# Transformer layer with sign-weight attention and integer-quantised SiLU-gated feed-forward network

A Trainium2 kernel in raw Bass, and a series of changes to it. Each change is traced through the code, then its result is given.

The kernel normalises the hidden states, forms queries, keys and values from weight signs and magnitudes, runs attention over 32 units, and then runs the gated feed-forward network in two halves, one for each batch entry. Before and while attention runs, the feed-forward weights are prepared in DRAM: SP or GpSimd presets a tile of `wscr` with negated zero points, and GpSimd adds the integer weights with an accumulating DMA. In the feed-forward part SP streams weight blocks into the four-slot `ring`, PE multiplies them, ScalarE and VectorE scale the PSUM banks, and GpSimd splits each hidden tile into high and low halves in `hT`. After the matmuls of a half, PE transposes the sums and the residual rows are added before SP stores them. All order between engines and DMAs comes from explicit semaphore counts.

## The inputs

The reference program's inputs, by name, type and shape:

~~~text
L0_attn_hidden_states: float32 [2, 1024, 1024]
L0_attn_q_weight: float32 [1024, 1024]
L0_attn_q_scale: float32 [1024]
L0_attn_k_weight: float32 [256, 1024]
L0_attn_k_scale: float32 [256]
L0_attn_v_weight: float32 [256, 1024]
L0_attn_v_scale: float32 [256]
L0_attn_o_weight: float32 [1024, 1024]
L0_attn_o_scale: float32 [1024]
L0_ffn_gate_w: int32 [1024, 3584]
L0_ffn_gate_z: int32 [8, 3584]
L0_ffn_gate_s: float32 [8, 3584]
L0_ffn_up_w: int32 [1024, 3584]
L0_ffn_up_z: int32 [8, 3584]
L0_ffn_up_s: float32 [8, 3584]
L0_ffn_down_w: int32 [3584, 1024]
L0_ffn_down_z: int32 [28, 1024]
L0_ffn_down_s: float32 [28, 1024]
~~~

## The kernel

This version passes the check below. Parts that the changes do not touch are left out, as marked.

~~~python
import concourse.bass as bass
from concourse import mybir
from contextlib import ExitStack
P = 128
T, H = 2048, 1024
S = 1024
KT = H // P
I = 3584
IT = I // P
PAIRS = IT // 2
D = 32
FQ, FK = 8, 2
NC = T // 512
NX = T // P
EPS = 1e-5
FMAX = 3.4028234663852886e38
XS = 256.0
QB = 4096.0
MU = 16384.0
UNITS, STEPS = 32, 512
LEAD = 25
TILES = 3 * IT
HALVES = 2
RING = 4
FLOOR = 2.0 ** -60
FIRST_WEIGHTS = 28
ADD_BEHIND = {4 + (9 * m + 1) // 2: FIRST_WEIGHTS + m for m in range(TILES - FIRST_WEIGHTS)}
RMAX = bass.bass_isa.ReduceOp.max
def round_of(u, kt):
    return 8 * u + kt
def duo_of(u, j, hp):
    return 8 * u + 2 * j + hp
EARLY_ROWS = [(2, p, h) for p in (10, 11) for h in range(2)] + [(3, p, h) for p in range(9) for h in range(2)] + [(3, p, 0) for p in range(9, 12)]
EARLY = len(EARLY_ROWS)
def early_row(c, p, h):
    return [EARLY_ROWS.index((c, p, h))] if (c, p, h) in EARLY_ROWS else []
def prob_slot(e):
    return (e + 2) % 8
def by_vector(u, hp):
    return u == UNITS - 1 and hp == 1
OUTPUTS = 2 * 2 * FQ
WO_GROUPS = ((0, 2), (2, 5), (5, 8))
def wo_group(k):
    return [a <= k < b for a, b in WO_GROUPS].index(True)
GU_VISITS = 8 * IT
DN_VISITS = 2 * 2 * IT
HALF_VISITS = GU_VISITS + DN_VISITS
TURNS = (1, 2)
def gu_visit(hf, t, g):
    return HALF_VISITS * hf + 16 * (t // 2) + 2 * g + t % 2
def dn_visit(hf, oh, it, s):
    return HALF_VISITS * hf + GU_VISITS + 2 * IT * oh + 2 * it + s
DN_BLOCKS = 2 * (IT // 4)
HALF_BLOCKS = IT + DN_BLOCKS
def gu_block(hf, t):
    return HALF_BLOCKS * hf + t
def dn_block(hf, oh, q):
    return HALF_BLOCKS * hf + IT + (IT // 4) * oh + q
def block_visit(k):
    hf, j = k // HALF_BLOCKS, k % HALF_BLOCKS
    if j < IT:
        return gu_visit(hf, j, KT - 1)
    oh, q = (j - IT) // (IT // 4), (j - IT) % (IT // 4)
    return dn_visit(hf, oh, 4 * q + 3, 1)
class Tally:
    def __init__(self, sem):
        self.sem, self.base, self.n = sem, 0, 0
    def inc(self, ins):
        self.n += 1
        return ins.then_inc(self.sem, 1)
    def value(self):
        return self.base + self.n
    def enter(self, start, i, per):
        self.base, self.n = start + i * per, 0
    def leave(self, total):
        self.base, self.n = 0, total
def layer_kernel(nc, x, wq, sq, wk, sk, wv, sv, wo, so, gw, gz, gs, uw, uz, us, dw, dz, ds, out, zscr, wscr, yscr, kscr, vscr, rscr):
    f32, f16, i32 = mybir.dt.float32, mybir.dt.float16, mybir.dt.int32
    ALU = mybir.AluOpType
    ACT = mybir.ActivationFunctionType
    AX = mybir.AxisListType.X
    add, sub, mult, amin, amax, iseq = ALU.add, ALU.subtract, ALU.mult, ALU.min, ALU.max, ALU.is_equal
    ctx = ExitStack()
    with ctx:
        def sb(name, shape, dt=f32):
            return ctx.enter_context(nc.sbuf_tensor(name, shape, dt))
        def sem(name):
            return ctx.enter_context(nc.semaphore(name))
        xT = sb("xT", [P, 2, 2, KT, S], f16)
        zone = sb("zone", [P, 139 * 256])
        zone_a = zone[:, 0:64 * 256]
        zone_b = zone[:, 64 * 256:139 * 256]
        def view(zone, kb, words, dt=f32):
            v = zone[:, kb * 256:kb * 256 + words]
            return v if dt == f32 else v.bitcast(dt)
        x_all = view(zone_a, 0, 16384).rearrange("p (b n c) -> p b n c", b=2, n=16)
        def x_tile(i):
            c, j = i // 4, i % 4
            return x_all[:, c // 2, 4 * j:4 * j + 4, 256 * (c % 2):256 * (c % 2) + 256]
        def quarters(v):
            return v.rearrange("p (n c) -> p n c", n=4)
# ... lines 102 to 109 left out
        def output(p):
            return rv2[:, p, :] if p < 2 else outs[:, p % 3, :]
# ... lines 112 to 135 left out
        snat_d = snat[64:64 + IT, :]
        hT = view(zone, 0, 28672, f16).rearrange("p (t h c) -> p t h c", t=IT, h=2)
        ring = view(zone, 112, 4096, f16).rearrange("p (n c) -> p n c", n=RING)
        sil = view(zone, 128, 2048).rearrange("p (n c) -> p n c", n=2)
        def x_half(hf):
            return xT[:, hf].rearrange("p h k t -> p (h k t)").bitcast(f32)
        znat = x_half(1)[0:IT, 0:3072].bitcast(i32)
        zf16 = x_half(1)[0:IT, 3072:4608].bitcast(f16)
        def sums(hf, oh):
            return x_half(hf)[:, 4096 * oh:4096 * oh + 4096].rearrange("p (o c) -> p o c", o=4)
        def rows(hf, n):
            if hf == 0:
                return view(zone, 96 + 8 * (n % 2), 2048).rearrange("p (b c) -> p b c", b=4)
            return x_half(0)[:, 2048 * n:2048 * n + 2048].rearrange("p (b c) -> p b c", b=4)
        id32 = sb("id32", [P, P])
        id16 = sb("id16", [P, P], f16)
        zone_c = sb("zone_c", [P, 768])
        bn = zone_c[:, 0:NX * 12].rearrange("p (n c) -> p n c", n=NX)
        mask = zone_c[:, 256:768]
        mrow = zone_c[0:16, 0:256].bitcast(f16).rearrange("p (n h c) -> p n h c", n=2, h=2)
        tab = zone_c[:, 0:IT * 16].rearrange("p (t m g) -> p t m g", t=IT, m=2)
        dtab = zone_c[:, IT * 16:IT * 24].rearrange("p (t o) -> p t o", t=IT)
        cmx = zone_c[:, IT * 24:IT * 26].rearrange("p (t m) -> p t m", t=IT)
        sm = sb("sm", [P, 274])
        def cols(a, n):
            return sm[:, a:a + n]
        ssum, spar, cc = cols(0, 20), cols(20, 20), cols(40, 20)
        mv = cols(60, 32).rearrange("p (n c) -> p n c", n=NX)
        ve, sd_, rs, t4 = cols(92, 4), cols(96, 4), cols(100, 4), cols(104, 4)
        fl, mark = cols(108, NX), cols(124, NX)
        cm, cmr, fac, gam = cols(140, 3), cols(143, 3), cols(146, 3), cols(149, 1)
        pmx, pmr, pmr2 = (cols(190 + 28 * j, 28) for j in range(3))
# ... lines 168 to 174 left out
        ps = ctx.enter_context(nc.psum_tensor("ps", [P, 8, 512], f32))
        def bank16(b):
            return ps[:, b, :].bitcast(f16)
        def turn_bank(i):
            return 2 if i in (1, 3) else 6
        def output_bank(n):
            return n % 4 if n < 12 else n % 6 if n < 36 else 3 + n % 3 if n < 46 else 6 + n % 2
        def output_before(n):
            same = [m for m in range(n) if output_bank(m) == output_bank(n)]
            return same[-1] if same else None
        def attention_bank(n):
            return n % 2 if n < 16 else 6 + n % 2
        names = """x_first0 x_first1 x_first2 x_first3 x_in1 x_in2 x_in3 w_in0 w_in1 w_in2 w_in3 w_in4 w_in5 w_in6 w_in7 par_in snat_in znat_in z_out ident sgn_done abs_done wT_pe wT_out wTv_out
            stat_ok std_ok norm_ok xc_ok h_ok l_ok xh_pe xl_pe xh_out xl_out xlv_out snat_pe z_ok cmx_ok cmt_pe dg_ok pmr_pe pmr_ok
            cm_ok cmr_ok fac_ok chain
            qkv_pe y_ok mask_ok r_ok h2_ok lq_ok v_pe v_out
            kv_out q_in0 q_in1 q_in2 m_in0 m_in1 m_in2 k_in0 k_in1 v_in0 v_in1 const_ok
            s_pe max_ok top_ok m_pe mrow_ok sumv_ok tab_ok st_pe exp_ok pv_pe dn_pe sum_ok ev_ok evd_ok
            dc_in0 dc_in1 rc_ok rs_out rb_in0 rb_in1 mu_ok oh_ok ol_ok
            first0 first1 first2 first3 preset0 preset1 preset2 preset3 weights0 weights1 weights2 weights3 wgu_in0 wgu_in1 wd_in evb_ok
            wo_in0 wo_in1 wo_in2 wo_in3 wosgn_ok woabs_ok woT_pe woT_out co_ok o_pe yo_ok ro_ok acc_ok
            y_out0 y_out1 y_out2 y_out3 wr_in0 wr_in1 wr_in2 wr_in3
            first_pe second_pe act_ok dve_ok hi_ok lo_ok add_ok y_in0 y_in1 y_in2 y_in3 xr_in0 xr_in1 turn_pe turn_ok out_ok""".split()
        s = {n: sem(n) for n in names}
        WSRC = [(wq, i * P) for i in range(FQ)] + [(wk, i * P) for i in range(FK)] + [(wv, i * P) for i in range(FK)]
        NW = len(WSRC)
        QKV = [10, 11] + list(range(10))
        def channels(c, p):
            return QKV[p] if c < NC - 1 else ([10, 11, 8, 9] + list(range(8)))[p]
        def wait_sum(engine, u, j, hp):
            if by_vector(u, hp):
                engine.wait_ge(s["sumv_ok"], j + 1)
            elif u == UNITS - 1:
                engine.wait_ge(s["sum_ok"], duo_of(u, 0, 0) + j + 1)
            else:
                engine.wait_ge(s["sum_ok"], duo_of(u, j, hp) + 1)
        def by_dve(k):
            return k % 2 == 1 and k >= 7
        def wait_weights(engine, k):
            if by_dve(k):
                engine.wait_ge(s["wTv_out"], (k - 5) // 2)
            else:
                engine.wait_ge(s["wT_out"], k + 1 if k < 7 else k // 2 + 4)
        def wait_low_parts(engine, n):
            engine.wait_ge(s["xlv_out"], min(n, 2) if n < 4 else 3)
            if n >= 3:
                engine.wait_ge(s["xl_out"], 1 if n < 5 else n - 3)
        block = ctx.enter_context(nc.Block())
        @block.sync
        def _(sp):
            def load_x(c):
                for i in range(4 * c, 4 * c + 4):
                    b, r0 = i // 8, (i % 8) * P
                    sp.dma_start(x_tile(i), quarters(x[b, r0:r0 + P, :])).then_inc(s[f"x_in{c}" if c else f"x_first{i}"], 16)
# ... lines 229 to 259 left out
            def load_k(g):
                for part, to in ((0, 0), (0, 32), (1, 64)):
                    sp.dma_start(kst[to:to + 32, g % 2, :], kscr[g // 4, part, 32 * (g % 4):32 * (g % 4) + 32, :]
                                 ).then_inc(s[f"k_in{g % 2}"], 16)
            def load_v(g):
                sp.dma_start(vst[:, g % 2, :, :].rearrange("p k d -> p (k d)"), vscr[g, :, :]).then_inc(s[f"v_in{g % 2}"], 16)
            def load_m(u):
                sp.wait_ge(s["mrow_ok"], u + 1)
                for part in range(2):
                    sp.dma_start(qst[u % 3][96 + part:97 + part, :, :].rearrange("a h (q c) -> a (h q) c", q=4),
                                 mrow[:, u % 2, part, :]).then_inc(s[f"m_in{u % 3}"], 16)
            def store_kv(b):
                sp.dma_start(kscr[2 * b:2 * b + 2].rearrange("n h p c -> p n h c"), kz[:, 2 * b:2 * b + 2, :, :]
                             ).then_inc(s["kv_out"], 16)
                sp.dma_start(vscr[8 * b:8 * b + 8].rearrange("g p c -> p g c"),
                             vz[:, 8 * b:8 * b + 8, :, :].rearrange("p g k d -> p g (k d)")).then_inc(s["kv_out"], 16)
# ... lines 276 to 281 left out
            def store_inverse(u):
                sp.wait_ge(s["rc_ok"], u + 1)
                sp.dma_start(rscr[u, :].rearrange("(p i) -> p i", i=16), dcp[:, u % 2, :]).then_inc(s["rs_out"], 16)
            def spread_inverse(u):
                sp.wait_ge(s["rs_out"], 16 * (u + 1))
                for h in range(4):
                    sp.dma_start(den[32 * h:32 * h + 32, u % 2, :], rscr[u, 512 * h:512 * h + 512].partition_broadcast(32)
                                 ).then_inc(s[f"rb_in{u % 2}"], 16)
# ... lines 290 to 303 left out
            sp.wait_ge(s["v_out"], 8)
            store_kv(1)
            def load_tables():
                sp.wait_ge(s["st_pe"], 32 * (UNITS - 2))
                sp.dma_start(snat_g, gs.rearrange("g (t c) -> t g c", c=P)).then_inc(s["snat_in"], 16)
                sp.dma_start(snat_u, us.rearrange("g (t c) -> t g c", c=P)).then_inc(s["snat_in"], 16)
                sp.dma_start(snat_d, ds).then_inc(s["snat_in"], 16)
            def load_wo(i):
                if i >= 4:
                    sp.wait_ge(s["wosgn_ok"], i - 3)
                    sp.wait_ge(s["woabs_ok"], i - 3)
                sp.dma_start(woraw[i], wo[i * P:(i + 1) * P, :]).then_inc(s[f"wo_in{i % 4}"], 16)
            def preset_weights(n):
                t, m = n // 3, n % 3
                if n >= 4:
                    sp.wait_ge(s[f"weights{n % 4}"], 16 * (n // 4))
                sp.dma_start(wscr[t, m, :, :], zscr[t, m, :].partition_broadcast(P)).then_inc(s[f"preset{n % 4}"], 16)
            sp.wait_ge(s["z_out"], 16)
            for e in range(STEPS):
                u, k = e // 16, e % 16
                if e % 9 == 0 and FIRST_WEIGHTS + e // 9 < TILES:
                    preset_weights(FIRST_WEIGHTS + e // 9)
                if u % 2 == 0 and k == 2 and u + 2 < UNITS:
                    if u:
                        sp.wait_ge(s["pv_pe"], round_of(u, 0))
                    load_v(u // 2 + 1)
                if k == 7 and u:
                    compact_sums(u - 1)
                if k == 8 and u + 1 < UNITS:
                    load_m(u + 1)
# ... lines 334 to 345 left out
                    load_q(u + 3)
                    if u % 2 == 1:
                        load_k(u // 2 + 2)
            def load_block(k):
                hf, j, buf = k // HALF_BLOCKS, k % HALF_BLOCKS, k % RING
                if j < IT:
                    src = wscr[j, 0:2, :, :].rearrange("m p c -> p m c")
                    dst = ring[:, buf, :].rearrange("p (m c) -> p m c", m=2)
                else:
                    oh, q = (j - IT) // (IT // 4), (j - IT) % (IT // 4)
                    src = wscr[4 * q:4 * q + 4, 2, :, 512 * oh:512 * oh + 512].rearrange("t p c -> p t c")
                    dst = ring[:, buf, :].rearrange("p (t c) -> p t c", t=4)
                if k >= RING:
                    sp.wait_ge(s["second_pe"], block_visit(k - RING) + 1)
                sp.dma_start(dst, src).then_inc(s[f"wr_in{buf}"], 16)
            def store_y(n):
                ot, b, s2 = n % 16 // 2, n // 16, n % 2
                sp.wait_ge(s["acc_ok"], n + 1)
                sp.dma_start(yscr[ot, :, b * S + s2 * 512:b * S + s2 * 512 + 512], ro[:, n % 4, :]).then_inc(s[f"y_out{n % 4}"], 16)
            def load_sums(hf, oh):
                src = yscr[4 * oh:4 * oh + 4, :, hf * S:(hf + 1) * S].rearrange("o p c -> p o c")
                sp.dma_start(sums(hf, oh), src).then_inc(s[f"y_in{2 * hf + oh}"], 16)
            def rows_of(of, hf, n):
                oh, th = n // 2, n % 2
                return of[hf, 512 * th:512 * th + 512, 512 * oh:512 * oh + 512].rearrange("(b p) c -> p b c", p=P)
            def load_rows(hf, n):
                sp.dma_start(rows(hf, n), rows_of(x, hf, n)).then_inc(s[f"xr_in{n % 2}"], 16)
            def store_rows(hf, n):
                sp.wait_ge(s["turn_ok"], 4 * (4 * hf + n) + 4)
                sp.dma_start(rows_of(out, hf, n), rows(hf, n)).then_inc(s["out_ok"], 16)
            def store_blocks(n):
                for b in range(4):
                    sp.wait_ge(s["turn_ok"], 4 * (4 + n) + b + 1)
                    sp.dma_start(rows_of(out, 1, n)[:, b, :], rows(1, n)[:, b, :]).then_inc(s["out_ok"], 16)
            sp.wait_ge(s["pv_pe"], round_of(UNITS - 1, 5) + 1)
            wait_sum(sp, UNITS - 1, 2, 1)
            load_wo(2)
            sp.wait_ge(s["pv_pe"], round_of(UNITS - 1, 6) + 1)
            wait_sum(sp, UNITS - 1, 3, 0)
            load_wo(3)
            wait_sum(sp, UNITS - 1, 3, 1)
            load_wo(4)
            sp.wait_ge(s["wosgn_ok"], 2)
            sp.wait_ge(s["woabs_ok"], 2)
            load_wo(5)
            for n in range(OUTPUTS):
                if n == 1:
                    compact_sums(UNITS - 1)
                elif n == 2:
                    store_inverse(UNITS - 1)
                elif n == 4:
                    spread_inverse(UNITS - 1)
                elif n == 3:
                    sp.wait_ge(s["wosgn_ok"], 3)
                    sp.wait_ge(s["woabs_ok"], 3)
                    load_wo(6)
                elif n == 5:
                    sp.wait_ge(s["dn_pe"], 4 * UNITS)
                    load_wo(7)
                elif n == 12:
                    for j in range(4):
                        sp.wait_ge(s[f"weights{j}"], 16 * (TILES // 4))
                    sp.wait_ge(s["wosgn_ok"], 5)
                    sp.wait_ge(s["woabs_ok"], 5)
                    load_block(0)
                    load_block(1)
                elif n == 18:
                    sp.wait_ge(s["ol_ok"], UNITS)
                    load_block(2)
                    load_block(3)
                store_y(n)
            for j in range(4):
                sp.wait_ge(s[f"y_out{j}"], 16 * (OUTPUTS // 4))
            for k in range(RING, gu_block(0, IT - 1) + 1):
                load_block(k)
            for k in range(dn_block(0, 0, 0), dn_block(0, 0, 0) + RING):
# ... lines 422 to 426 left out
            def turn_rows(j, n):
                sp.wait_ge(s["second_pe"], dn_visit(0, 1, IT - 1, 1) + 1)
                load_rows(0, n)
                load_rows(0, n + 1)
# ... lines 431 to 433 left out
                store_rows(0, n + 1)
                sp.wait_ge(s["out_ok"], 16 * (n + 2))
            turn_rows(TURNS[0], 0)
            turn_rows(TURNS[1], 2)
            for k in range(gu_block(1, 8), dn_block(1, 0, 0) + RING):
                load_block(k)
# ... lines 440 to 445 left out
            for n in range(4):
                store_blocks(n)
            sp.wait_ge(s["out_ok"], 16 * (4 + 16))
        @block.gpsimd
        def _(pool):
            nc.gpsimd.memset(id32[:], 0.0).then_inc(s["ident"], 1)
            nc.gpsimd.memset(id16[:], 0.0).then_inc(s["ident"], 1)
            pool.wait_ge(s["ident"], 2)
            for m in (id32, id16):
                nc.gpsimd.affine_select(out=m[:], in_=m[:], compare_op=ALU.not_equal, fill=1.0, base=0,
                                        pattern=[[-1, P]], channel_multiplier=1).then_inc(s["ident"], 1)
            pool.wait_ge(s["cm_ok"], 1)
            nc.gpsimd.partition_all_reduce(cmr, cm, P, RMAX).then_inc(s["cmr_ok"], 1)
            def add_weights(n):
                t, m = n // 3, n % 3
                if n < FIRST_WEIGHTS:
                    pool.wait_ge(s[f"first{n % 4}"], 16 * (n // 4 + 1))
                else:
                    pool.wait_ge(s[f"preset{n % 4}"], 16 * ((n - FIRST_WEIGHTS) // 4 + 1))
                if m < 2:
                    src = (gw, uw)[m].rearrange("(g p) i -> p g i", p=P)[:, :, t * P:(t + 1) * P]
                    dst = wscr[t, m, :, :].rearrange("p (g c) -> p g c", g=KT)
                else:
                    src, dst = dw[t * P:(t + 1) * P, :], wscr[t, m, :, :]
                nc.gpsimd.dma_start(dst, src, accum_op=add, max_dma_last_dim=4096).then_inc(s[f"weights{n % 4}"], 16)
            def preset_first(n):
                t, m = n // 3, n % 3
                nc.gpsimd.dma_start(wscr[t, m, :, :], zscr[t, m, :].partition_broadcast(P)).then_inc(s[f"first{n % 4}"], 16)
            pool.wait_ge(s["z_out"], 16)
            for n in range(4):
                preset_first(n)
            for n in range(FIRST_WEIGHTS):
                if n >= 4:
                    pool.wait_ge(s[f"weights{n % 4}"], 16 * (n // 4))
                add_weights(n)
                if n + 4 < FIRST_WEIGHTS:
                    preset_first(n + 4)
            pool.wait_ge(s["kv_out"], 32)
            nc.gpsimd.memset(kst[96:98, :, :], MU).then_inc(s["const_ok"], 1)
            pool.wait_ge(s["const_ok"], 1)
            nc.gpsimd.memset(ones, 1.0).then_inc(s["const_ok"], 1)
            def add_pair(u, j, hp):
                n, e = duo_of(u, j, hp), 16 * u + 4 * j + hp
                pool.wait_ge(s["exp_ok"], 2 * (e + 3))
                if n == 2:
                    pool.wait_ge(s["kv_out"], 64)
                if n >= 3:
                    pool.wait_ge(s["dn_pe"], (n - 3) // 2 + 1)
                nc.gpsimd.tensor_tensor(duo[n % 3], prob[:, prob_slot(e), :], prob[:, prob_slot(e + 2), :], add).then_inc(s["sum_ok"], 1)
            def divide(u):
                pool.wait_ge(s[f"rb_in{u % 2}"], 64 * (u // 2 + 1))
                nc.gpsimd.tensor_tensor(num[:, u % 2, :], num[:, u % 2, :], den[:, u % 2, :], mult).then_inc(s["mu_ok"], 1)
            def tail_of(u):
                pool.wait_ge(s["oh_ok"], u + 1)
                c0 = 512 * (u % 2)
                nc.gpsimd.tensor_tensor(qz[:, u // 2, 1, c0:c0 + 512], num[:, u % 2, :], qz[:, u // 2, 0, c0:c0 + 512], sub
                                        ).then_inc(s["ol_ok"], 1)
            for u in range(UNITS):
                for j in range(4):
                    for hp in range(2):
                        if not by_vector(u, hp):
                            add_pair(u, j, hp)
                        n = duo_of(u, j, hp)
                        if n in ADD_BEHIND:
                            add_weights(ADD_BEHIND[n])
                    if u >= 2 and j == 0:
                        divide(u - 2)
                    if u >= 2 and j == 2:
                        tail_of(u - 2)
            for u in range(UNITS - 2, UNITS):
                divide(u)
                tail_of(u)
            for j in range(4):
                pool.wait_ge(s[f"y_out{j}"], 16 * (OUTPUTS // 4))
            def split_hidden(hf, t):
                n = IT * hf + t
                pool.wait_ge(s["dve_ok"], gu_visit(hf, t, KT - 1) + 1)
                nc.gpsimd.tensor_copy(hT[:, t, 0, :], sil[:, t % 2, :]).then_inc(s["hi_ok"], 1)
                pool.wait_ge(s["hi_ok"], n + 1)
                nc.gpsimd.tensor_tensor(hT[:, t, 1, :], sil[:, t % 2, :], hT[:, t, 0, :], sub).then_inc(s["lo_ok"], 1)
            def add_attention(hf, oh, s2):
                pool.wait_ge(s["act_ok"], dn_visit(hf, oh, IT - 1, s2) + 1)
                pool.wait_ge(s[f"y_in{2 * hf + oh}"], 16)
                to = sums(hf, oh)[:, 2 * s2, :]
                nc.gpsimd.tensor_tensor(to, to, sil[:, s2, :], add).then_inc(s["add_ok"], 1)
            for hf in range(HALVES):
                for t in range(IT):
                    if hf == 1 and t == 24:
                        pool.wait_ge(s["out_ok"], 16 * 4)
                    split_hidden(hf, t)
                for oh in range(2):
                    for s2 in range(2):
                        add_attention(hf, oh, s2)
        @block.scalar
        def _(act):
            A = nc.scalar.activation
            def evac_high(i):
                act.wait_ge(s["xh_pe"], i + 1)
                if i == 8:
                    act.wait_ge(s["z_out"], 16)
                A(xT[:, i // 8, 0, :, (i % 8) * P:(i % 8 + 1) * P], bank16(turn_bank(i)).rearrange("p (k c) -> p k c", k=KT),
                  ACT.Copy).then_inc(s["xh_out"], 1)
            def evac_low(i):
                act.wait_ge(s["xl_pe"], i + 1)
                A(xT[:, i // 8, 1, :, (i % 8) * P:(i % 8 + 1) * P], bank16(turn_bank(i) + 1).rearrange("p (k c) -> p k c", k=KT),
                  ACT.Copy).then_inc(s["xl_out"], 1)
            def signs(k):
                act.wait_ge(s[f"w_in{k % 8}"], 16 * (k // 8 + 1))
                if k >= 2:
                    act.wait_ge(s["wT_pe"], k - 1)
                A(wsg[:, k % 2, :], wraw[:, k % 8, :], ACT.Sign).then_inc(s["sgn_done"], 1)
# ... lines 557 to 562 left out
            def deviation(c):
                act.wait_ge(s["stat_ok"], c + 1)
                A(sd_, ve, ACT.Sqrt).then_inc(s["std_ok"], 1)
# ... lines 566 to 683 left out
            def evacuate_values(u):
                act.wait_ge(s["pv_pe"], round_of(u, 7) + 1)
                if u >= 2:
                    act.wait_ge(s["ol_ok"], u - 1)
                A(num[:, u % 2, :], ps[:, 6, :], ACT.Copy).then_inc(s["ev_ok"], 1)
# ... lines 689 to 693 left out
            def head_of(u):
                act.wait_ge(s["mu_ok"], u + 1)
                c0 = 512 * (u % 2)
                A(qz[:, u // 2, 0, c0:c0 + 512], num[:, u % 2, :], ACT.Copy).then_inc(s["oh_ok"], 1)
# ... lines 698 to 740 left out
            def act_gate(hf, t, g):
                v, s2 = gu_visit(hf, t, g), t % 2
                pair = ps[:, 4 * s2:4 * s2 + 2, :]
                act.wait_ge(s["first_pe"], v + 1)
                if g < KT - 1:
                    A(pair, pair, ACT.Copy, scale=tab[:, t, 0, g:g + 1]).then_inc(s["act_ok"], 1)
                else:
                    if IT * hf + t >= 2:
                        act.wait_ge(s["lo_ok"], IT * hf + t - 1)
                    if t < 2 and hf == 1:
                        act.wait_ge(s["add_ok"], 4)
                    A(sil[:, s2, :].rearrange("p (a c) -> p a c", a=2), pair, ACT.Silu,
                      scale=tab[:, t, 0, g:g + 1]).then_inc(s["act_ok"], 1)
            def act_down(hf, oh, it, s2):
                o = 4 * oh + 2 * s2
                pair = ps[:, 4 * s2:4 * s2 + 2, :]
                act.wait_ge(s["first_pe"], dn_visit(hf, oh, it, s2) + 1)
                if it < IT - 1:
                    A(pair, pair, ACT.Copy, scale=dtab[:, it, o:o + 1]).then_inc(s["act_ok"], 1)
                else:
                    act.wait_ge(s["lo_ok"], IT * (hf + 1))
                    if oh:
                        act.wait_ge(s["add_ok"], 4 * hf + s2 + 1)
                    A(sil[:, s2, :].rearrange("p (a c) -> p a c", a=2), pair, ACT.Copy,
                      scale=dtab[:, it, o:o + 1]).then_inc(s["act_ok"], 1)
            for hf in range(HALVES):
                for j in range(PAIRS):
                    for g in range(KT):
                        for s2 in range(2):
                            act_gate(hf, 2 * j + s2, g)
                for oh in range(2):
                    for it in range(IT):
                        for s2 in range(2):
                            act_down(hf, oh, it, s2)
        @block.vector
        def _(dve):
            V = nc.vector
            ch = Tally(s["chain"])
            def settle():
                dve.wait_ge(s["chain"], ch.value())
            def magnitude(k):
                f = QKV[k]
                dve.wait_ge(s[f"w_in{k % 8}"], 16 * (k // 8 + 1))
                V.tensor_reduce(ssum[:, f:f + 1], wraw[:, k % 8, :], AX, add,
                                apply_absolute_value=True).then_inc(s["abs_done"], 1)
            def moments(tiles):
                for i in tiles:
                    ch.inc(V.bn_stats(bn[:, i, 0:6], x_tile(i)[:, 0:2, :]))
                    ch.inc(V.bn_stats(bn[:, i, 6:12], x_tile(i)[:, 2:4, :]))
            def statistics(c):
# ... lines 791 to 794 left out
                b4 = slice(4 * c, 4 * c + 4)
                V.tensor_scalar(ve, mv[:, b4, 1], EPS, None, add).then_inc(s["stat_ok"], 1)
                ch.inc(V.tensor_scalar(fl[:, b4], mv[:, b4, 1], 0.0, 0.0, mult, iseq))
                ch.inc(V.tensor_scalar(mark[:, b4], mv[:, b4, 0], 0.0, None, mult))
                settle()
                ch.inc(V.tensor_scalar(fl[:, b4], fl[:, b4], XS, None, mult))
            def inverse_deviation(c):
# ... lines 802 to 809 left out
                settle()
                ch.inc(V.tensor_scalar(t4, t4, -0.5, 1.5, mult, add))
                settle()
                ch.inc(V.tensor_tensor(rs, rs, t4, mult))
# ... lines 814 to 835 left out
            def place_low(i):
                dve.wait_ge(s["xl_pe"], i + 1)
                V.tensor_copy(xT[:, 0, 1, :, i * P:(i + 1) * P], bank16(turn_bank(i) + 1).rearrange("p (k c) -> p k c", k=KT)
                              ).then_inc(s["xlv_out"], 1)
# ... lines 840 to 878 left out
            def negate_zeros():
                dve.wait_ge(s["znat_in"], 48)
                V.tensor_scalar(zf16, znat, -1.0, None, mult).then_inc(s["z_ok"], 1)
# ... lines 882 to 898 left out
            def guard_output(c, p):
                clamp_output(c, p)
                keep_numbers(c, p)
# ... lines 902 to 914 left out
            def top_max(u):
                dve.wait_ge(s["max_ok"], 32 * u + 32)
                V.tensor_reduce(mtop, mxs[:, u % 2, :, :].rearrange("p h c -> p c h"), AX, amax).then_inc(s["top_ok"], 1)
# ... lines 918 to 923 left out
            def invert(u):
                dve.wait_ge(s[f"dc_in{u % 2}"], 64 * (u // 2 + 1))
                V.reciprocal(dcp[:, u % 2, :], dcp[:, u % 2, :]).then_inc(s["rc_ok"], 1)
            place_weights(7)
            for c in range(NC):
# ... lines 929 to 964 left out
                if c + 1 < NC:
                    tail(c, 11)
            def add_pair(u, j, hp):
                n, e = duo_of(u, j, hp), 16 * u + 4 * j + hp
                dve.wait_ge(s["exp_ok"], 2 * (e + 3))
                dve.wait_ge(s["dn_pe"], (n - 3) // 2 + 1)
                V.tensor_tensor(duo[n % 3], prob[:, prob_slot(e), :], prob[:, prob_slot(e + 2), :], add).then_inc(s["sumv_ok"], 1)
            def limited(table, sizes, wide, mask):
                ch.inc(V.scalar_tensor_tensor(sizes, table, -1.0, table, mult, amax))
# ... lines 974 to 1045 left out
            def output_magnitude(i):
                dve.wait_ge(s[f"wo_in{i % 4}"], 16 * (i // 4 + 1))
                V.tensor_reduce(ssum[:, 12 + i:13 + i], woraw[i], AX, add,
                                apply_absolute_value=True).then_inc(s["woabs_ok"], 1)
            def output_scales(group):
# ... lines 1051 to 1054 left out
            def evac_output_weights(i):
                dve.wait_ge(s["woT_pe"], i + 1)
                V.tensor_copy(woT[:, i, :], bank16(2 + i % 2)).then_inc(s["woT_out"], 1)
# ... lines 1058 to 1100 left out
            for j in (2, 3):
                for hp in range(2):
                    wait_sum(dve, UNITS - 1, j, hp)
            for n in range(OUTPUTS):
                guard_attention(n)
# ... lines 1106 to 1121 left out
            def dve_up(hf, t, g):
                v, s2 = gu_visit(hf, t, g), t % 2
                pair = ps[:, 4 * s2 + 2:4 * s2 + 4, :]
                dve.wait_ge(s["second_pe"], v + 1)
                if g < KT - 1:
                    V.tensor_scalar(pair, pair, tab[:, t, 1, g:g + 1], None, mult).then_inc(s["dve_ok"], 1)
                else:
                    dve.wait_ge(s["act_ok"], v + 1)
                    h = sil[:, s2, :].rearrange("p (a c) -> p a c", a=2)
                    V.scalar_tensor_tensor(h, pair, tab[:, t, 1, g:g + 1], h, mult, mult).then_inc(s["dve_ok"], 1)
            def dve_down(hf, oh, it, s2):
                o = 4 * oh + 2 * s2 + 1
                pair = ps[:, 4 * s2 + 2:4 * s2 + 4, :]
                dve.wait_ge(s["second_pe"], dn_visit(hf, oh, it, s2) + 1)
                if it < IT - 1:
                    V.tensor_scalar(pair, pair, dtab[:, it, o:o + 1], None, mult).then_inc(s["dve_ok"], 1)
                else:
                    dve.wait_ge(s[f"y_in{2 * hf + oh}"], 16)
                    to = sums(hf, oh)[:, 2 * s2 + 1, :].rearrange("p (a c) -> p a c", a=2)
                    V.scalar_tensor_tensor(to, pair, dtab[:, it, o:o + 1], to, mult, add).then_inc(s["dve_ok"], 1)
            def dve_turn(hf, n, s2):
                m, th = 4 * hf + n, n % 2
                dve.wait_ge(s[f"xr_in{n % 2}"], 16 * (n // 2 + 1) if hf == 0 else 16 * 4)
                for b in range(4):
                    i = 8 * hf + 4 * th + b
                    dve.wait_ge(s["turn_pe"], 4 * m + b + 1)
                    V.scalar_tensor_tensor(rows(hf, n)[:, b, :], ps[:, 4 * s2 + b, :], mark[:, i:i + 1], rows(hf, n)[:, b, :],
                                           add, add).then_inc(s["turn_ok"], 1)
            for hf in range(HALVES):
                for j in range(PAIRS):
                    if hf == 1 and j in TURNS:
                        for th in range(2):
                            dve_turn(0, 2 * TURNS.index(j) + th, th)
                    for g in range(KT):
                        for s2 in range(2):
                            dve_up(hf, 2 * j + s2, g)
                for oh in range(2):
                    for it in range(IT):
# ... lines 1160 to 1164 left out
        def _(pe):
            MM = nc.tensor.matmul
            TR = nc.tensor.transpose
# ... lines 1168 to 1242 left out
            def key_scores(m):
                e, a = m // 2, m % 2
                u, kt, hp = e // 16, e % 16 // 2, e % 2
                if m % 32 == 0:
                    pe.wait_ge(s[f"m_in{u % 3}"], 32 * (u // 3 + 1))
                if m >= 3:
                    pe.wait_ge(s["exp_ok"], m - 2)
                for b in range(4):
                    last = MM(ps[32 * b:32 * b + 32, 3 + m % 3, :], kst[0:98, u // 2 % 2, kt * P + 32 * b:kt * P + 32 * b + 32],
                              qst[u % 3][0:98, 2 * hp + a, :], start=True, stop=True)
                last.then_inc(s["st_pe"], 1)
            def values(u, kt):
# ... lines 1255 to 1266 left out
            def pair_sums(u, j):
                n = duo_of(u, j, 0)
                for hp in range(2):
                    wait_sum(pe, u, j, hp)
                if j == 0:
                    pe.wait_ge(s["mrow_ok"], min(u + 2, UNITS))
                    if u:
                        pe.wait_ge(s["evd_ok"], u)
# ... lines 1275 to 1289 left out
            def turn_maxima():
                pe.wait_ge(s["cmx_ok"], 1)
                TR(ps[0:2 * IT, 0, 0:P], cmx.rearrange("p t m -> p (t m)"), id32[:]).then_inc(s["cmt_pe"], 1)
# ... lines 1293 to 1400 left out
            def pe_gate_up(hf, t, g):
                v, s2, buf = gu_visit(hf, t, g), t % 2, gu_block(hf, t) % RING
                if g == 0:
                    pe.wait_ge(s[f"wr_in{buf}"], 16 * (gu_block(hf, t) // RING + 1))
                for m, freed, done in ((0, "act_ok", "first_pe"), (1, "dve_ok", "second_pe")):
                    if v >= 2:
                        pe.wait_ge(s[freed], v - 1)
                    elif (v, m) == (1, 1):
                        pe.wait_ge(s["yo_ok"], OUTPUTS)
                    for c in range(2):
                        for part in range(2):
                            last = MM(ps[:, 4 * s2 + 2 * m + c, :], ring[:, buf, m * H + g * P:m * H + (g + 1) * P],
                                      xT[:, hf, part, g, c * 512:(c + 1) * 512],
                                      start=(g == 0 and part == 0), stop=(part == 1), skip_group_check=(g > 0))
                    last.then_inc(s[done], 1)
            def pe_down(hf, oh, it, s2):
                v, k = dn_visit(hf, oh, it, s2), dn_block(hf, oh, it // 4)
                if s2 == 0:
                    if it % 4 == 0:
                        pe.wait_ge(s[f"wr_in{k % RING}"], 16 * (k // RING + 1))
                    pe.wait_ge(s["lo_ok"], IT * hf + it + 1)
                for m, freed, done in ((0, "act_ok", "first_pe"), (1, "dve_ok", "second_pe")):
                    pe.wait_ge(s[freed], v - 1)
                    o = 2 * s2 + m
                    for c in range(2):
                        for part in range(2):
                            last = MM(ps[:, 4 * s2 + 2 * m + c, :],
                                      ring[:, k % RING, (it % 4) * 512 + o * P:(it % 4) * 512 + (o + 1) * P],
                                      hT[:, it, part, c * 512:(c + 1) * 512],
                                      start=(it == 0 and part == 0), stop=(part == 1), skip_group_check=(it > 0))
                    last.then_inc(s[done], 1)
            def pe_turn(hf, n, s2, visits):
                oh, th = n // 2, n % 2
                pe.wait_ge(s["act_ok"], visits)
                pe.wait_ge(s["dve_ok"], visits)
                pe.wait_ge(s["add_ok"], 4 * hf + 2 * oh + 2)
                if hf == 1 and n >= 2:
                    pe.wait_ge(s["turn_ok"], 4 * (4 + n - 1))
                for b in range(4):
                    c0 = (4 * th + b) * P
                    for o in range(4):
                        last = TR(ps[:, 4 * s2 + b, o * P:(o + 1) * P], sums(hf, oh)[:, o, c0:c0 + P], id32[:])
                    last.then_inc(s["turn_pe"], 1)
            for hf in range(HALVES):
                for j in range(PAIRS):
                    if hf == 1 and j in TURNS:
                        n = 2 * TURNS.index(j)
                        for th in range(2):
                            pe_turn(0, n + th, th, gu_visit(1, 2 * j + th, 0) - 1)
                    for g in range(KT):
                        for s2 in range(2):
                            if hf == 1 and j in TURNS and g == 0:
                                pe.wait_ge(s["turn_ok"], 4 * (2 * TURNS.index(j) + s2 + 1))
                            pe_gate_up(hf, 2 * j + s2, g)
                for oh in range(2):
                    for it in range(IT):
                        for s2 in range(2):
                            pe_down(hf, oh, it, s2)
            for n in range(4):
                pe_turn(1, n, n % 2, HALVES * HALF_VISITS - (n == 0))
_INS = ['L0_attn_hidden_states', 'L0_attn_q_weight', 'L0_attn_q_scale', 'L0_attn_k_weight', 'L0_attn_k_scale',
        'L0_attn_v_weight', 'L0_attn_v_scale', 'L0_attn_o_weight', 'L0_attn_o_scale',
        'L0_ffn_gate_w', 'L0_ffn_gate_z', 'L0_ffn_gate_s', 'L0_ffn_up_w', 'L0_ffn_up_z', 'L0_ffn_up_s',
        'L0_ffn_down_w', 'L0_ffn_down_z', 'L0_ffn_down_s']
def kernel(**inputs):
    import numpy as _np
    import concourse.bacc as _bacc
# ... lines 1468 to 1471 left out
    for name in _INS:
        a = _np.ascontiguousarray(inputs[name])
        arrays[f"in_{name}_dram"] = a
        args.append(nc.dram_tensor(f"in_{name}_dram", a.shape, _mybir.dt.from_np(a.dtype), kind="ExternalInput").ap())
    args.append(nc.dram_tensor("out_0_dram", (2, 1024, 1024), _mybir.dt.float32, kind="ExternalOutput").ap())
    args.append(nc.dram_tensor("zero_points", (28, 3, 1024), _mybir.dt.float16, kind="Internal").ap())
    args.append(nc.dram_tensor("dequantised", (28, 3, 128, 1024), _mybir.dt.float16, kind="Internal").ap())
    args_kv = [nc.dram_tensor("keys", (4, 2, 128, 1024), _mybir.dt.float16, kind="Internal").ap(),
               nc.dram_tensor("values", (16, 128, 256), _mybir.dt.float32, kind="Internal").ap(),
               nc.dram_tensor("inverse_sums", (32, 2048), _mybir.dt.float32, kind="Internal").ap()]
    args.append(nc.dram_tensor("attention", (8, 128, 2048), _mybir.dt.float32, kind="Internal").ap())
# ... lines 1483 to 1486 left out
~~~

## The check

Each version is built for the chip and then run in the instruction-level simulator with its race detector on. The run must end, and the outputs must be finite and agree with the reference within bounds. A version can fail by a data race (a PSUM bank conflict among them), a semaphore race, a deadlock, NaN or inf, wrong values, a read of memory that it has not written, or a refusal by the build. The simulator fills memory that was never written with NaN and refuses most reads of bytes that still belong to an earlier tile.

## Change 1, to the kernel above

~~~diff
--- before.py
+++ after.py
@@ -147,6 +147,8 @@
             if hf == 0:
                 return view(zone, 96 + 8 * (n % 2), 2048).rearrange("p (b c) -> p b c", b=4)
             return x_half(0)[:, 2048 * n:2048 * n + 2048].rearrange("p (b c) -> p b c", b=4)
+        def turned(n):
+            return view(zone, 88 + 4 * (n % 2), 1024).rearrange("p (b c) -> p b c", b=2)
         id32 = sb("id32", [P, P])
         id16 = sb("id16", [P, P], f16)
         zone_c = sb("zone_c", [P, 768])
@@ -194,7 +196,7 @@
             first0 first1 first2 first3 preset0 preset1 preset2 preset3 weights0 weights1 weights2 weights3 wgu_in0 wgu_in1 wd_in evb_ok
             wo_in0 wo_in1 wo_in2 wo_in3 wosgn_ok woabs_ok woT_pe woT_out co_ok o_pe yo_ok ro_ok acc_ok
             y_out0 y_out1 y_out2 y_out3 wr_in0 wr_in1 wr_in2 wr_in3
-            first_pe second_pe act_ok dve_ok hi_ok lo_ok add_ok y_in0 y_in1 y_in2 y_in3 xr_in0 xr_in1 turn_pe turn_ok out_ok""".split()
+            first_pe second_pe act_ok dve_ok hi_ok lo_ok add_ok half_ok mix_ok y_in0 y_in1 y_in2 y_in3 xr_in0 xr_in1 turn_pe turn_ok out_ok""".split()
         s = {n: sem(n) for n in names}
         WSRC = [(wq, i * P) for i in range(FQ)] + [(wk, i * P) for i in range(FK)] + [(wv, i * P) for i in range(FK)]
         NW = len(WSRC)
@@ -371,11 +373,12 @@
             def load_rows(hf, n):
                 sp.dma_start(rows(hf, n), rows_of(x, hf, n)).then_inc(s[f"xr_in{n % 2}"], 16)
             def store_rows(hf, n):
-                sp.wait_ge(s["turn_ok"], 4 * (4 * hf + n) + 4)
+                sp.wait_ge(s["turn_ok"], 2 * n + 2)
+                sp.wait_ge(s["mix_ok"], 2 * n + 2)
                 sp.dma_start(rows_of(out, hf, n), rows(hf, n)).then_inc(s["out_ok"], 16)
             def store_blocks(n):
                 for b in range(4):
-                    sp.wait_ge(s["turn_ok"], 4 * (4 + n) + b + 1)
+                    sp.wait_ge(s["turn_ok"], 8 + 4 * n + b + 1)
                     sp.dma_start(rows_of(out, 1, n)[:, b, :], rows(1, n)[:, b, :]).then_inc(s["out_ok"], 16)
             sp.wait_ge(s["pv_pe"], round_of(UNITS - 1, 5) + 1)
             wait_sum(sp, UNITS - 1, 2, 1)
@@ -528,11 +531,20 @@
                 pool.wait_ge(s[f"y_in{2 * hf + oh}"], 16)
                 to = sums(hf, oh)[:, 2 * s2, :]
                 nc.gpsimd.tensor_tensor(to, to, sil[:, s2, :], add).then_inc(s["add_ok"], 1)
+            def mix_rows(n):
+                pool.wait_ge(s[f"xr_in{n % 2}"], 16 * (n // 2 + 1))
+                for b in (1, 3):
+                    pool.wait_ge(s["half_ok"], 2 * n + (b + 1) // 2)
+                    nc.gpsimd.tensor_tensor(rows(0, n)[:, b, :], rows(0, n)[:, b, :], turned(n)[:, b // 2, :], add).then_inc(s["mix_ok"], 1)
             for hf in range(HALVES):
                 for t in range(IT):
                     if hf == 1 and t == 24:
                         pool.wait_ge(s["out_ok"], 16 * 4)
                     split_hidden(hf, t)
+                    if hf == 1 and t % 2 == 1 and (t + 1) // 2 in TURNS:
+                        n = 2 * TURNS.index((t + 1) // 2)
+                        mix_rows(n)
+                        mix_rows(n + 1)
                 for oh in range(2):
                     for s2 in range(2):
                         add_attention(hf, oh, s2)
@@ -763,8 +775,19 @@
                         act.wait_ge(s["add_ok"], 4 * hf + s2 + 1)
                     A(sil[:, s2, :].rearrange("p (a c) -> p a c", a=2), pair, ACT.Copy,
                       scale=dtab[:, it, o:o + 1]).then_inc(s["act_ok"], 1)
+            def act_turn(n, s2):
+                th = n % 2
+                for b in (1, 3):
+                    i = 4 * th + b
+                    act.wait_ge(s["turn_pe"], 4 * n + b + 1)
+                    if n >= 2:
+                        act.wait_ge(s["mix_ok"], 2 * (n - 2) + (b + 1) // 2)
+                    A(turned(n)[:, b // 2, :], ps[:, 4 * s2 + b, :], ACT.Identity, bias=mark[:, i:i + 1]).then_inc(s["half_ok"], 1)
             for hf in range(HALVES):
                 for j in range(PAIRS):
+                    if hf == 1 and j in TURNS:
+                        for th in range(2):
+                            act_turn(2 * TURNS.index(j) + th, th)
                     for g in range(KT):
                         for s2 in range(2):
                             act_gate(hf, 2 * j + s2, g)
@@ -1142,7 +1165,7 @@
             def dve_turn(hf, n, s2):
                 m, th = 4 * hf + n, n % 2
                 dve.wait_ge(s[f"xr_in{n % 2}"], 16 * (n // 2 + 1) if hf == 0 else 16 * 4)
-                for b in range(4):
+                for b in range(4) if hf else (0, 2):
                     i = 8 * hf + 4 * th + b
                     dve.wait_ge(s["turn_pe"], 4 * m + b + 1)
                     V.scalar_tensor_tensor(rows(hf, n)[:, b, :], ps[:, 4 * s2 + b, :], mark[:, i:i + 1], rows(hf, n)[:, b, :],
@@ -1435,7 +1458,7 @@
                 pe.wait_ge(s["dve_ok"], visits)
                 pe.wait_ge(s["add_ok"], 4 * hf + 2 * oh + 2)
                 if hf == 1 and n >= 2:
-                    pe.wait_ge(s["turn_ok"], 4 * (4 + n - 1))
+                    pe.wait_ge(s["turn_ok"], 8 + 4 * (n - 1))
                 for b in range(4):
                     c0 = (4 * th + b) * P
                     for o in range(4):
@@ -1450,7 +1473,8 @@
                     for g in range(KT):
                         for s2 in range(2):
                             if hf == 1 and j in TURNS and g == 0:
-                                pe.wait_ge(s["turn_ok"], 4 * (2 * TURNS.index(j) + s2 + 1))
+                                pe.wait_ge(s["turn_ok"], 2 * (2 * TURNS.index(j) + s2 + 1))
+                                pe.wait_ge(s["half_ok"], 2 * (2 * TURNS.index(j) + s2 + 1))
                             pe_gate_up(hf, 2 * j + s2, g)
                 for oh in range(2):
                     for it in range(IT):
~~~

For half 0's turned rows, VectorE now handles blocks 0 and 2, ScalarE copies blocks 1 and 3 into a new buffer `turned`, and GpSimd adds them in `mix_rows`, with `turn_ok` waits renumbered. Two things are to be checked: whether `turned` shares no words of `zone` with `hT` tiles still in use, and whether every `turn_ok` threshold matches the increments that `dve_turn` now makes.

Each `hT` tile takes 4 units of 256 words, so `turned(0)`, at 88, covers tile 22 and `turned(1)`, at 92, covers tile 23. `act_turn` waits on `turn_pe`, raised by transposes that PE runs behind all of `pe_down(0, ...)`, and PE finishes matmuls in program order, so half 0 has read both tiles. GpSimd runs `mix_rows` after t = 1 and t = 3, ahead of its own `split_hidden(1, 22)`. When n is 2 or 3 reuses a buffer, `act_turn` waits for `mix_ok` 1 to 4, one count per earlier read. The words are shared, but not with a tile in use.

`dve_turn` makes 2 increments per n in half 0, 8 in all, then 4 per n in half 1. `store_rows` needs `2 * n + 2`, with the same `mix_ok` count for blocks 1 and 3. `store_blocks` starts from 8. `pe_turn(1, 2)` needs 12 and n = 3 needs 16, when n - 2 has been read. Before gate-up, PE needs 2, 4, 6 and 8 on both `turn_ok` and `half_ok`, so both readers have left the banks. Every threshold matches.

Verdict: it passes the check.

Result: the version passed the check.

## Change 2, on top of change 1

~~~diff
--- before.py
+++ after.py
@@ -24,7 +24,6 @@
 RING = 4
 FLOOR = 2.0 ** -60
 FIRST_WEIGHTS = 28
-ADD_BEHIND = {4 + (9 * m + 1) // 2: FIRST_WEIGHTS + m for m in range(TILES - FIRST_WEIGHTS)}
 RMAX = bass.bass_isa.ReduceOp.max
 def round_of(u, kt):
     return 8 * u + kt
@@ -406,8 +405,6 @@
                     sp.wait_ge(s["dn_pe"], 4 * UNITS)
                     load_wo(7)
                 elif n == 12:
-                    for j in range(4):
-                        sp.wait_ge(s[f"weights{j}"], 16 * (TILES // 4))
                     sp.wait_ge(s["wosgn_ok"], 5)
                     sp.wait_ge(s["woabs_ok"], 5)
                     load_block(0)
@@ -508,9 +505,6 @@
                     for hp in range(2):
                         if not by_vector(u, hp):
                             add_pair(u, j, hp)
-                        n = duo_of(u, j, hp)
-                        if n in ADD_BEHIND:
-                            add_weights(ADD_BEHIND[n])
                     if u >= 2 and j == 0:
                         divide(u - 2)
                     if u >= 2 and j == 2:
@@ -541,6 +535,10 @@
                     if hf == 1 and t == 24:
                         pool.wait_ge(s["out_ok"], 16 * 4)
                     split_hidden(hf, t)
+                    if hf == 0:
+                        for n in range(FIRST_WEIGHTS + 3 * t, min(FIRST_WEIGHTS + 3 * t + 3, TILES)):
+                            pool.wait_ge(s[f"weights{n % 4}"], 16 * (n // 4))
+                            add_weights(n)
                     if hf == 1 and t % 2 == 1 and (t + 1) // 2 in TURNS:
                         n = 2 * TURNS.index((t + 1) // 2)
                         mix_rows(n)
~~~

The change moves the later `add_weights` calls from the attention loop to after `split_hidden` in half 0, and drops SP's wait on all `weights` semaphores before `load_block(0)`. Two things are to be checked: whether each `load_block` reads `wscr` only after that tile's accumulation has landed, and whether SP's `weights` waits in `preset_weights` can be met before GpSimd depends on SP's later work.

`load_block` waits only on `second_pe`. SP's remaining `weights` waits stand in `preset_weights` and go up to 16 * (83 // 4) = 320, which is 20 of the 21 additions on each semaphore. Tiles 80 to 83 lie beyond that, and `load_block(27)` reads tiles 81 and 82, so that read is unordered. It stands behind SP's loop over `STEPS`, so whatever stops SP in that loop comes first.

Before attention, GpSimd issues additions 0 to 27, which bring each `weights` semaphore to 7 * 16 = 112. `preset_weights` for n = 28 to 31 needs 112 and passes. At e = 36 it is called with n = 32 and needs `weights0` at 128, which takes `add_weights(28)`.

GpSimd now issues that addition behind `split_hidden(0, 0)`, and ahead of it waits for each `y_out` at 128. Those counts come from `store_y`, which SP reaches only after its loop. SP waits for GpSimd's addition, and that addition stands behind SP's stores. Attention stops too: `key_scores` at m = 96 needs `m_in0` at 64, and `load_m(3)` belongs to e = 40. Deadlock.

Verdict: it deadlocks.

Result: the version deadlocked.

~~~text
DeadlockException: Deadlock detected!
simulate(): machine quiescent with 53 timeline(s) still parked — deadlock:
  core 0 I-15837: parked on DeviceAcquire { device: Engine { engine: PE, component: WAIT_STAGE }, role: OTHER, parts: DeviceParts { mask: 65535, mode: 0 } }
  core 0 I-15837: parked on SemWait { wait: SyncWait { sync_type: semaphore, id: 168, ant_name: Some("max_ok"), wait_mode: sem_ge_imm, wait_value: Some(137), wait_reg: None }, receive_overhead_ns: 29 }
  core 0 I-15838: parked on DeviceAcquire { device: Engine { engine: PE, component: WAIT_STAGE }, role: OTHER, parts: DeviceParts { mask: 65535, mode: 0 } }
  core 0 I-15839: parked on DeviceAcquire { device: Engine { engine: PE, component: WAIT_STAGE }, role: OTHER, parts: DeviceParts { mask: 65535, mode: 0 } }
[cut]
~~~

## Change 3, to the kernel above

~~~diff
--- before.py
+++ after.py
@@ -315,8 +315,8 @@
                 sp.dma_start(woraw[i], wo[i * P:(i + 1) * P, :]).then_inc(s[f"wo_in{i % 4}"], 16)
             def preset_weights(n):
                 t, m = n // 3, n % 3
-                if n >= 4:
-                    sp.wait_ge(s[f"weights{n % 4}"], 16 * (n // 4))
+                if n >= FIRST_WEIGHTS + 4:
+                    sp.wait_ge(s[f"preset{n % 4}"], 16 * ((n - FIRST_WEIGHTS) // 4))
                 sp.dma_start(wscr[t, m, :, :], zscr[t, m, :].partition_broadcast(P)).then_inc(s[f"preset{n % 4}"], 16)
             sp.wait_ge(s["z_out"], 16)
             for e in range(STEPS):
@@ -357,6 +357,9 @@
                     dst = ring[:, buf, :].rearrange("p (t c) -> p t c", t=4)
                 if k >= RING:
                     sp.wait_ge(s["second_pe"], block_visit(k - RING) + 1)
+                if hf == 0:
+                    for n in ((3 * j, 3 * j + 1) if j < IT else [3 * t + 2 for t in range(4 * q, 4 * q + 4)]):
+                        sp.wait_ge(s[f"weights{n % 4}"], 16 * (n // 4 + 1))
                 sp.dma_start(dst, src).then_inc(s[f"wr_in{buf}"], 16)
             def store_y(n):
                 ot, b, s2 = n % 16 // 2, n // 16, n % 2
~~~

The change makes `preset_weights` wait on an earlier `preset` count instead of a `weights` count, and adds per-tile `weights` waits to `load_block` in half 0. Two things are to be checked: whether each `add_weights` starts only after its own `wscr` tile's preset has landed, and whether accumulating DMAs that increment one `weights` semaphore are ordered, so that each count names one tile.

For n of 28 and above, `add_weights` waits for `preset{n % 4}` at `16 * ((n - FIRST_WEIGHTS) // 4 + 1)`. Before SP issues preset n, from 32 on, it now waits until all earlier presets on that semaphore have landed. One preset per semaphore is in flight, so count 16 is tile 28 on `preset0` and count 32 is tile 32. SP waits only for its own DMAs there, so it cannot stall. The wait taken away guarded no bytes, since preset n and addition n - 4 write different tiles of `wscr`.

Additions n - 4 and n can now be in flight together on one `weights` semaphore. The Trainium skill's page "DMA: Bandwidth & Descriptors" says that such transfers can fill each other's count, so a middle count names no tile.

No reader depends on one. GpSimd's own waits reach at most 96, before it issues addition 28. SP still waits at `n == 12` for all four semaphores at 16 * 21 = 336, every increment that 84 additions can give, before `load_block(0)`. The 56 keys of `ADD_BEHIND` run from 4 to 252, below 256, so all are issued. The new waits ask for at most 336.

Verdict: it passes the check.

Result: the version passed the check.

## Change 4, to the kernel above

~~~diff
--- before.py
+++ after.py
@@ -375,7 +375,7 @@
                 sp.dma_start(rows_of(out, hf, n), rows(hf, n)).then_inc(s["out_ok"], 16)
             def store_blocks(n):
                 for b in range(4):
-                    sp.wait_ge(s["turn_ok"], 4 * (4 + n) + b + 1)
+                    sp.wait_ge(s["turn_ok"], 8 + 4 * n + b + 1)
                     sp.dma_start(rows_of(out, 1, n)[:, b, :], rows(1, n)[:, b, :]).then_inc(s["out_ok"], 16)
             sp.wait_ge(s["pv_pe"], round_of(UNITS - 1, 5) + 1)
             wait_sum(sp, UNITS - 1, 2, 1)
@@ -403,8 +403,6 @@
                     sp.wait_ge(s["dn_pe"], 4 * UNITS)
                     load_wo(7)
                 elif n == 12:
-                    for j in range(4):
-                        sp.wait_ge(s[f"weights{j}"], 16 * (TILES // 4))
                     sp.wait_ge(s["wosgn_ok"], 5)
                     sp.wait_ge(s["woabs_ok"], 5)
                     load_block(0)
~~~

The change lowers the `turn_ok` threshold in `store_blocks` to `8 + 4 * n + b + 1` and removes SP's wait on the four `weights` semaphores before `load_block(0)`. Two things are to be checked: whether each `load_block` reads `wscr` only after the accumulations into its tiles have landed, and whether `store_blocks` reads each block of `rows(1, n)` only after `dve_turn` has written it.

`preset_weights(n)` is now SP's only wait on `weights`. For n = 80 to 83 it asks for 16 * (n // 4) = 320, which covers 20 additions on each semaphore, up to tile 79. Each semaphore's last addition, the one that brings it to 336, is tile 80, 81, 82 or 83.

`load_block(27)` reads `wscr[27, 0:2]`, tiles 81 and 82. Its one wait is `second_pe` at `block_visit(23) + 1` = 192, a count of PE's matmuls. The additions travel on GpSimd's queue and the load on SP's. The Trainium skill's page "DMA: Bandwidth & Descriptors" gives the completion semaphore as the only order between a DMA that writes bytes and a later one that reads them. SP has waited for `weights1` at 320, not 336, so the read of tile 81 in `wscr` is unordered: a data race.

`store_blocks` holds a second fault. `dve_turn` makes 16 increments in half 0, so the threshold 9 for n = 0, b = 0 is met by `dve_turn(0, 2, ...)`, before `rows(1, 0)` is written. SP issues those stores after half 1's block loads, far behind `load_block(27)`, so the first fault is met first.

Verdict: it fails with a data race.

Result: the version failed with a data race.

~~~text
RaceCondition: Single-core race (core 0)
READ(dequantised) without proper synchronization with prior op WRITE(dequantised) that updates weights1 to 336, but this READ only waited on weights1 >= 320. Both are SDMA packets (numbered per (queue, engine) ring, over the whole run, in the order their producers registered them): prior is packets on SWDGE queue 0 (qPoolDynamic) engines 0,1,2,3,4,5,6,7,8,9,10,11,12,13,14,15 (#109 on engine 0); current is packets on HWDGE queue of SP (qSPDynamicHW) engines 0,1,2,3,4,5,6,7,8,9,10,11,12,13,14,15 (#966 on engine 0): different DMA queues, and nothing but a waited semaphore orders packets across qu [cut]
[cut]
~~~
